# A change to a kernel

A Trainium2 kernel in raw Bass. Each change is traced through the code before it is run; then its result is given, and at the end why.

## The inputs

From the reference program:

~~~python
kernel_name = 'mk_conv_preact_d2_conv_nchw256_r2_2fc7af'
~~~

The reference program's inputs, by name, type and shape:

~~~text
x: float32 [4, 128, 48, 48]
L0_conv_w_offset: float32 [27, 128, 3, 3]
L0_conv_b_offset: float32 [27]
L0_conv_w_conv: float32 [128, 128, 3, 3]
L0_conv_b_conv: float32 [128]
L0_conv_gamma: float32 [128]
L0_conv_beta: float32 [128]
L1_conv_weight: float32 [128, 128, 3, 3]
L1_conv_bias: float32 [128]
~~~

## The kernel

This version passes the check below.

~~~python
import concourse.bass as bass
from concourse import mybir
from contextlib import ExitStack
F32 = mybir.dt.float32
I32 = mybir.dt.int32
ALU = mybir.AluOpType
ACT = mybir.ActivationFunctionType
P = 128
B, H, W = 4, 48, 48
HW = H * W
TAPS = 9
PW = W + 2
TILES = 3
CP = TILES * P
ROWS = CP // W
CHUNKS = HW // CP
PAIRS = CHUNKS // 2
ALL = B * CHUNKS
GROUP = 4
EPS = 1e-5
TT = 20
TG = 4
LEAD = 64
TABLE = LEAD + TT * P
ROUND = 12582912.0
NEWTON = 3
RSTEPS = 3 + 3 * NEWTON
LERPS = 3 * TILES
def build(nc, x_d, woff_d, wconv_d, w1_d, boff_d, par_d, grid_d, out_d):
    tables = [nc.dram_tensor(f"corner_table{b}", [TABLE, 4 * P], F32, kind="Internal").ap() for b in range(B)]
    with ExitStack() as ctx:
        def sb(name, shape, dt=F32):
            return ctx.enter_context(nc.sbuf_tensor(name, shape, dt))
        def ps(name):
            return ctx.enter_context(nc.psum_tensor(name, [P, 512], F32))
        def sem(name):
            return ctx.enter_context(nc.semaphore(name))
        x = sb("x", [P, B * HW])
        o = sb("o", [P, B * HW])
        xn = sb("xn", [P, B * PW, PW])
        xt = sb("xt", [P, 52 * PW])
        tok = sb("tok", [P, TT, P])
        g = sb("g", [P, TAPS, TILES, 4, P])
        acc = sb("acc", [P, 3, TILES, P])
        cols = sb("cols", [P, 2, CP])
        woff = sb("woff", [P, TAPS, 27])
        wconv = sb("wconv", [P, TAPS, P])
        w1 = tok[:, 0:TAPS, :]
        boff = sb("boff", [27, 1])
        par = sb("par", [P, 5])
        grid = sb("grid", [P, CHUNKS, TILES, 18])
        ident = sb("ident", [P, P])
        gavg = sb("gavg", [P, P])
        om = sb("om", [27, CP])
        mask = sb("mask", [P, TILES, 9])
        pos = sb("pos", [P, TILES, 18])
        low = sb("low", [P, TILES, 18])
        frac = sb("frac", [P, TILES, 18])
        rest = sb("rest", [P, TILES, 18])
        my = sb("my", [P, 2, TILES, 9])
        idxf = sb("idxf", [P, TILES, 9])
        idx = sb("idx", [P, 2, TILES, 9], I32)
        wt = sb("wt", [P, 2, 4, TILES, 9])
        bst = sb("bst", [P, CHUNKS, 6])
        mv = sb("mv", [P, 2])
        dev = sb("dev", [P, 2])
        gn = sb("gn", [P, 2 * B, 2])
        ost = sb("ost", [P, ALL, 6])
        omv = sb("omv", [P, 2])
        rq = sb("rq", [P, 3])
        bna = sb("bna", [P, 4])
        OM, OT, TP0, TP1, CO0, CO1, PT0, PT1 = (ps(n) for n in ("OM", "OT", "TP0", "TP1", "CO0", "CO1", "PT0", "PT1"))
        TP, CO, PT = (TP0, TP1), (CO0, CO1), (PT0, PT1)
        ST = OT[:, 500:502]
        x0a_in, x0b_in, xr_in, wo_in, wc_in, w1_in, gr_in = (sem(n) for n in ("x0a_in", "x0b_in", "xr_in", "wo_in", "wc_in", "w1_in", "gr_in"))
        consts = sem("consts")
        st = sem("st")
        dv = sem("dv")
        gm_done = sem("gm_done")
        gn_ready = sem("gn_ready")
        mvr = sem("mvr")
        xt_ready = sem("xt_ready")
        xn_ready = sem("xn_ready")
        tok_turned = sem("tok_turned")
        tok_ready = sem("tok_ready")
        ends = sem("ends")
        tabled = sem("tabled")
        om_ready = sem("om_ready")
        om_copied = sem("om_copied")
        om_turned = sem("om_turned")
        mask_ready = sem("mask_ready")
        idx_ready = sem("idx_ready")
        gathered = [sem(f"gathered{k}") for k in range(TAPS)]
        scaled = sem("scaled")
        lerped = sem("lerped")
        turned = sem("turned")
        copied = sem("copied")
        conved = sem("conved")
        out_copied = sem("out_copied")
        granted = sem("granted")
        passed = sem("passed")
        ix = sem("ix")
        rs = sem("rs")
        ostat = sem("ostat")
        warm = sem("warm")
        bn_ready = sem("bn_ready")
        relued = sem("relued")
        summed = sem("summed")
        normed = sem("normed")
        conv1 = sem("conv1")
        fin = sem("fin")
        stored = sem("stored")
        block = ctx.enter_context(nc.Block())
        def interior(t, row, rows):
            return t[:, bass.ds(row, rows), 1:1 + W]
        def gn_of(n, i):
            return gn[:, bass.ds(n, 1), i]
        def rows_of(t, start, n):
            return t[:, bass.ds(start, n)].rearrange("p (r w) -> p r w", w=W)
        def alone(eng):
            eng.sem_inc(passed, 1)
        @block.sync
        def _(sp):
            sp.sem_inc(scaled, TAPS * TILES)
            sp.sem_inc(lerped, TAPS * LERPS)
            sp.sem_inc(turned, TAPS)
            sp.sem_inc(copied, TAPS)
            sp.sem_inc(conved, TAPS)
            sp.sem_inc(out_copied, 2)
            sp.sem_inc(fin, 2)
            sp.sem_inc(granted, 1)
            sp.dma_start(x[:, 0:HW // 2], x_d[:, 0, 0:HW // 2]).then_inc(x0a_in, 16)
            sp.dma_start(x[:, HW // 2:HW], x_d[:, 0, HW // 2:]).then_inc(x0b_in, 16)
            sp.dma_start(woff[:], woff_d).then_inc(wo_in, 16)
            sp.dma_start(boff[:], boff_d).then_inc(wo_in, 16)
            sp.dma_start(grid[:], grid_d).then_inc(gr_in, 16)
            sp.dma_start(x[:, HW:].rearrange("p (b n) -> p b n", b=B - 1), x_d[:, 1:B]).then_inc(xr_in, 16)
            sp.dma_start(wconv[:], wconv_d).then_inc(wc_in, 16)
            sp.dma_start(par[:], par_d).then_inc(wc_in, 16)
            sp.wait_ge(consts, 11)
            zeros = acc[0:LEAD].rearrange("p a t c -> p (a t c)")[:, 0:4 * P]
            for b in range(B):
                sp.dma_start(tables[b][0:LEAD], zeros).then_inc(ends, 16)
                sp.dma_start(tables[b][TABLE - LEAD:TABLE], zeros).then_inc(ends, 16)
            sp.wait_ge(ends, 2 * B * 16)
            for b in range(B):
                for j in range(TT // TG):
                    sp.wait_ge(tok_ready, b * (TT // TG) + (j + 1))
                    for q in range(4):
                        shift = PW * (q // 2) + q % 2
                        row = LEAD + j * TG * P - shift
                        dst = tables[b][row:row + TG * P, q * P:(q + 1) * P]
                        sp.dma_start(dst.rearrange("(t p) c -> p t c", p=P), tok[:, j * TG:(j + 1) * TG, :]).then_inc(tabled, 16)
            sp.wait_ge(tabled, B * 16 * TT)
            sp.dma_start(w1, w1_d).then_inc(w1_in, 16)
            with sp.Fori(0, B * PAIRS) as i:
                sp.wait_ge(fin, 2 * i + 4)
                sp.dma_start(out_d[:, bass.ds(i * (2 * CP), 2 * CP)], x[:, bass.ds(i * (2 * CP), 2 * CP)]).then_inc(stored, 16)
            sp.wait_ge(stored, 16 * B * PAIRS)
        @block.gpsimd
        def _(pl):
            xn4 = xn[:].rearrange("p (b r) w -> p b r w", b=B)
            xt3 = xt[:].rearrange("p (r w) -> p r w", w=PW)
            pl.memset(xt3[:, 0:1], 0.0).then_inc(consts, 1)
            pl.memset(xt3[:, 1 + H:], 0.0).then_inc(consts, 1)
            pl.memset(xt3[:, 1:1 + H, 0:PW:PW - 1], 0.0).then_inc(consts, 1)
            pl.memset(xn4[:, :, 0:PW:PW - 1, :], 0.0).then_inc(consts, 1)
            pl.memset(xn4[:, :, 1:1 + H, 0:PW:PW - 1], 0.0).then_inc(consts, 1)
            pl.memset(acc[:], 0.0).then_inc(consts, 1)
            pl.memset(ident[:], 0.0).then_inc(consts, 1)
            pl.memset(gavg[:], 1.0 / GROUP).then_inc(consts, 1)
            pl.wait_ge(consts, 8)
            pl.affine_select(out=ident[:], in_=ident[:], compare_op=ALU.not_equal, fill=1.0, base=0,
                             pattern=[[-1, P]], channel_multiplier=1).then_inc(consts, 1)
            gv = gavg[:].rearrange("p (a b) -> p a b", b=GROUP)
            pl.affine_select(out=gv, in_=gv, compare_op=ALU.is_ge, fill=0.0, base=0,
                             pattern=[[-GROUP, P // GROUP], [0, GROUP]], channel_multiplier=1).then_inc(consts, 1)
            pl.wait_ge(consts, 10)
            pl.affine_select(out=gv, in_=gv, compare_op=ALU.is_ge, fill=0.0, base=GROUP - 1,
                             pattern=[[GROUP, P // GROUP], [0, GROUP]], channel_multiplier=-1).then_inc(consts, 1)
            for b in range(B):
                pl.wait_ge(tabled, (b + 1) * (16 * TT))
                with pl.Fori(0, PAIRS) as i:
                    for par2 in range(2):
                        c = 2 * i + (b * CHUNKS + par2)
                        pl.wait_ge(idx_ready, c + 1)
                        for k in range(TAPS):
                            pl.wait_ge(lerped, c * (TAPS * LERPS) + (k + 1) * LERPS)
                            alone(pl)
                            for t in range(TILES):
                                pl.indirect_dma_start(
                                    out=g[:, k, t].rearrange("p q c -> p (q c)"), out_offset=None, in_=tables[b],
                                    in_offset=bass.IndirectOffsetOnAxis(ap=idx[:, par2, t, k:k + 1], axis=0),
                                ).then_inc(gathered[k], 16)
        @block.tensor
        def _(pe):
            def group_stats(n):
                pe.wait_ge(mvr, 2 * n + 1)
                nc.tensor.matmul(ST[:, 0:1], gavg[:], mv[:, 0:1], start=True, stop=True).then_inc(gm_done, 1)
                pe.wait_ge(mvr, 2 * n + 2)
                nc.tensor.matmul(ST[:, 1:2], gavg[:], dev[:, 1:2], start=True, stop=True).then_inc(gm_done, 1)
            def turn_image(b):
                pe.wait_ge(xt_ready, b + 1)
                for j in range(TT // TG):
                    if j >= 2:
                        pe.wait_ge(tok_ready, b * (TT // TG) + (j - 1))
                    for t in range(TG):
                        n = (j * TG + t) * P
                        last = nc.tensor.transpose(PT[j % 2][:, t * P:(t + 1) * P], xt[:, n:n + P], ident[:])
                    last.then_inc(tok_turned, 1)
            def offset_conv(row, taps=range(TAPS)):
                for k in taps:
                    last = nc.tensor.matmul(OM[0:27, 0:CP], woff[:, k, :],
                                            xn[:, bass.ds(row + k // 3, ROWS), k % 3:k % 3 + W],
                                            start=(k == 0), stop=(k == TAPS - 1))
                if taps[-1] == TAPS - 1:
                    last.then_inc(om_ready, 1)
            def turn_offsets(n):
                pe.wait_ge(om_copied, n + 1)
                alone(pe)
                for t in range(TILES):
                    last = nc.tensor.transpose(OT[:, 32 * t:32 * t + 27], om[:, t * P:(t + 1) * P], ident[0:27, 0:27])
                last.then_inc(om_turned, 1)
            def conv_tap(c, k, par2):
                pe.wait_ge(copied, c * TAPS + (TAPS + k + 1))
                nc.tensor.matmul(CO[par2][:, 0:CP], wconv[:, k, :], cols[:, (par2 + k) % 2, :],
                                 start=(k == 0), stop=(k == TAPS - 1)).then_inc(conved, 1)
            def chunk(c, par2, row, drain, ahead):
                for k in range(TAPS):
                    if ahead and k < 3:
                        offset_conv(row, range(3 * k, 3 * k + 3))
                    if drain and k == 0:
                        conv_tap(c - 1, TAPS - 1, 1 - par2)
                    pe.wait_ge(lerped, c * (TAPS * LERPS) + (TAPS * LERPS + (k + 1) * LERPS))
                    pe.wait_ge(copied, c * TAPS + (TAPS + k - 1))
                    for t in range(TILES):
                        last = nc.tensor.transpose(TP[(par2 + k) % 2][:, t * P:(t + 1) * P], acc[:, k % 3, t, :], ident[:])
                    last.then_inc(turned, 1)
                    if k == 1:
                        pe.wait_ge(out_copied, c + 1)
                    if k:
                        conv_tap(c, k - 1, par2)
                    if ahead and k == 3:
                        turn_offsets(c + 1)
            pe.wait_ge(consts, 11)
            group_stats(0)
            turn_image(0)
            pe.wait_ge(wo_in, 32)
            pe.wait_ge(xn_ready, 1)
            offset_conv(0)
            turn_offsets(0)
            with pe.Fori(1, B) as b:
                group_stats(b)
            pe.wait_ge(wc_in, 32)
            pe.wait_ge(granted, 1)
            chunk(0, 0, ROWS, False, True)
            with pe.Fori(0, B - 1) as b:
                turn_image(b + 1)
                pe.wait_ge(xn_ready, b + 2)
                alone(pe)
                with pe.Fori(0, PAIRS - 1) as i:
                    c = b * CHUNKS + 2 * i
                    chunk(c + 1, 1, b * PW + i * (2 * ROWS) + 2 * ROWS, True, True)
                    chunk(c + 2, 0, b * PW + i * (2 * ROWS) + 3 * ROWS, True, True)
                c = b * CHUNKS + (CHUNKS - 1)
                chunk(c, 1, (b + 1) * PW, True, True)
                chunk(c + 1, 0, (b + 1) * PW + ROWS, True, True)
            with pe.Fori(0, PAIRS - 1) as i:
                c = 2 * i + (B - 1) * CHUNKS
                chunk(c + 1, 1, i * (2 * ROWS) + ((B - 1) * PW + 2 * ROWS), True, True)
                chunk(c + 2, 0, i * (2 * ROWS) + ((B - 1) * PW + 3 * ROWS), True, True)
            chunk(ALL - 1, 1, None, True, False)
            conv_tap(ALL - 1, TAPS - 1, 1)
            def layer1_chunk(c, par2, row, normed_chunks):
                pe.wait_ge(normed, normed_chunks)
                pe.wait_ge(fin, c + 1)
                for k in range(TAPS):
                    last = nc.tensor.matmul(CO[par2][:, 0:CP], w1[:, k, :],
                                            xn[:, bass.ds(row + k // 3, ROWS), k % 3:k % 3 + W],
                                            start=(k == 0), stop=(k == TAPS - 1))
                last.then_inc(conv1, 1)
            def layer1(b, ahead):
                c = b * CHUNKS
                layer1_chunk(c, 0, b * PW, c + 2)
                layer1_chunk(c + 1, 1, b * PW + ROWS, c + 3)
                if ahead:
                    group_stats(b + (B + 1))
                with pe.Fori(1, PAIRS - 1) as i:
                    c = b * CHUNKS + 2 * i
                    layer1_chunk(c, 0, b * PW + i * (2 * ROWS), c + 2)
                    layer1_chunk(c + 1, 1, b * PW + i * (2 * ROWS) + ROWS, c + 3)
                layer1_chunk(b * CHUNKS + CHUNKS - 2, 0, b * PW + (CHUNKS - 2) * ROWS, b * CHUNKS + CHUNKS)
                layer1_chunk(b * CHUNKS + CHUNKS - 1, 1, b * PW + (CHUNKS - 1) * ROWS, b * CHUNKS + CHUNKS)
            pe.wait_ge(w1_in, 16)
            group_stats(B)
            with pe.Fori(0, B - 1) as b:
                layer1(b, True)
            layer1(B - 1, False)
        @block.scalar
        def _(act):
            def norm_xn(b):
                act.wait_ge(gn_ready, b + 1)
                nc.scalar.activation(interior(xn, b * PW + 1, H), rows_of(x, b * HW, HW), ACT.Identity,
                                     scale=gn_of(b, 0), bias=gn_of(b, 1)).then_inc(xn_ready, 1)
            def copy_tok(b):
                act.wait_ge(tabled, b * (16 * TT))
                copy_tok_banks(b)
            def copy_tok_banks(b):
                for j in range(TT // TG):
                    act.wait_ge(tok_turned, b * (TT // TG) + (j + 1))
                    nc.scalar.activation(tok[:, j * TG:(j + 1) * TG, :].rearrange("p t c -> p (t c)"), PT[j % 2][:], ACT.Copy).then_inc(tok_ready, 1)
            def copy_offsets(n):
                act.wait_ge(om_ready, n + 1)
                nc.scalar.activation(om[:], OM[0:27, 0:CP], ACT.Identity, bias=boff[:]).then_inc(om_copied, 1)
            def masks(n):
                act.wait_ge(om_turned, n + 1)
                nc.scalar.activation(mask[:], OT[:, 0:96].rearrange("p (t n) -> p t n", n=32)[:, :, 18:27], ACT.Sigmoid).then_inc(mask_ready, 1)
            def copy_cols(c, k, par2):
                act.wait_ge(turned, c * TAPS + (TAPS + k + 1))
                act.wait_ge(conved, c * TAPS + (TAPS + k - 1))
                nc.scalar.activation(cols[:, (par2 + k) % 2, :], TP[(par2 + k) % 2][:, 0:CP], ACT.Copy).then_inc(copied, 1)
            def copy_out(c, par2):
                act.wait_ge(conved, c * TAPS + 2 * TAPS)
                nc.scalar.activation(o[:, bass.ds(c * CP, CP)], CO[par2][:, 0:CP], ACT.Identity, bias=par[:, 0:1]).then_inc(out_copied, 1)
            def chunk(c, par2, drain, ahead):
                act.wait_ge(idx_ready, c + 1)
                for k in range(TAPS):
                    act.wait_ge(gathered[k], c * (16 * TILES) + 16 * TILES)
                    act.wait_ge(turned, c * TAPS + (TAPS + k - 2))
                    for t in range(TILES):
                        nc.scalar.activation(acc[:, k % 3, t, :], g[:, k, t, 0, :], ACT.Copy,
                                             scale=wt[:, par2, 0, t, k:k + 1]).then_inc(scaled, 1)
                    if drain and k == 0:
                        copy_cols(c - 1, TAPS - 1, 1 - par2)
                    if drain and k == 1:
                        copy_out(c - 1, 1 - par2)
                    if k:
                        copy_cols(c, k - 1, par2)
                    if ahead and k == 3:
                        copy_offsets(c + 1)
                    if ahead and k == 4:
                        masks(c + 1)
            act.wait_ge(consts, 11)
            nc.scalar.activation(mask[:], acc[:, 0, :, 0:9], ACT.Sigmoid).then_inc(warm, 1)
            act.wait_ge(x0b_in, 16)
            norm_xn(0)
            copy_tok_banks(0)
            act.wait_ge(wo_in, 32)
            copy_offsets(0)
            masks(0)
            act.wait_ge(granted, 1)
            act.wait_ge(wc_in, 32)
            act.wait_ge(xr_in, 16)
            chunk(0, 0, False, True)
            with act.Fori(0, B - 1) as b:
                norm_xn(b + 1)
                copy_tok(b + 1)
                with act.Fori(0, PAIRS) as i:
                    chunk(b * CHUNKS + 2 * i + 1, 1, True, True)
                    chunk(b * CHUNKS + 2 * i + 2, 0, True, True)
            with act.Fori(0, PAIRS - 1) as i:
                chunk(2 * i + ((B - 1) * CHUNKS + 1), 1, True, True)
                chunk(2 * i + ((B - 1) * CHUNKS + 2), 0, True, True)
            chunk(ALL - 1, 1, True, False)
            copy_cols(ALL - 1, TAPS - 1, 1)
            copy_out(ALL - 1, 1)
            act.wait_ge(bn_ready, 1)
            with act.Fori(0, B) as b:
                with act.Fori(0, CHUNKS) as j:
                    s = b * HW + j * CP
                    nc.scalar.activation(o[:, bass.ds(s, CP)], o[:, bass.ds(s, CP)], ACT.Relu, scale=bna[:, 0:1], bias=bna[:, 1:2]).then_inc(relued, 1)
                act.wait_ge(gn_ready, b + (B + 1))
                with act.Fori(0, CHUNKS) as j:
                    nc.scalar.activation(interior(xn, b * PW + j * ROWS + 1, ROWS), rows_of(x, b * HW + j * CP, CP), ACT.Identity,
                                         scale=gn_of(b + B, 0), bias=gn_of(b + B, 1)).then_inc(normed, 1)
        @block.vector
        def _(dve):
            def rsqrt(n, out, var):
                done = [0]
                def step(ins):
                    done[0] += 1
                    ins.then_inc(rs, 1)
                    dve.wait_ge(rs, n * RSTEPS + done[0])
                v, y, t = rq[:, 0:1], rq[:, 1:2], rq[:, 2:3]
                step(nc.vector.tensor_scalar(v, var, EPS, None, ALU.add))
                step(nc.vector.tensor_scalar(t.bitcast(I32), v.bitcast(I32), 1, None, ALU.arith_shift_right))
                step(nc.vector.tensor_scalar(y.bitcast(I32), t.bitcast(I32), -1.0, float(0x5F3759DF), ALU.mult, ALU.add))
                for i in range(NEWTON):
                    step(nc.vector.tensor_tensor(t, y, y, ALU.mult))
                    step(nc.vector.scalar_tensor_tensor(t, t, -0.5, v, ALU.mult, ALU.mult))
                    step(nc.vector.scalar_tensor_tensor(out if i == NEWTON - 1 else y, t, 1.5, y, ALU.add, ALU.mult))
            def group_norm(n, s0, nr):
                dve.wait_ge(st, s0)
                alone(dve)
                nc.vector.bn_aggr(mv[:], bst[:].rearrange("p a b -> p (a b)")).then_inc(mvr, 1)
                dve.wait_ge(gm_done, 2 * n + 1)
                dve.wait_ge(mvr, 2 * n + 1)
                nc.vector.tensor_tensor(dev[:, 0:1], mv[:, 0:1], ST[:, 0:1], ALU.subtract).then_inc(dv, 1)
                dve.wait_ge(dv, n + 1)
                nc.vector.scalar_tensor_tensor(dev[:, 1:2], dev[:, 0:1], dev[:, 0:1], mv[:, 1:2], ALU.mult, ALU.add).then_inc(mvr, 1)
                dve.wait_ge(gm_done, 2 * n + 2)
                rsqrt(nr, gn_of(n, 0), ST[:, 1:2])
                nc.vector.scalar_tensor_tensor(gn_of(n, 1), ST[:, 0:1], -1.0, gn_of(n, 0), ALU.mult, ALU.mult).then_inc(gn_ready, 1)
            def statistics(b):
                s0 = b * CHUNKS
                for j in range(CHUNKS):
                    if isinstance(b, int) and j == CHUNKS // 2:
                        dve.wait_ge(x0b_in, 16)
                    nc.vector.bn_stats(bst[:, j, :], x[:, bass.ds(b * HW + j * CP, CP)]).then_inc(st, 1)
                group_norm(b, s0 + CHUNKS, b)
            def norm_xt(b):
                dve.wait_ge(gn_ready, b + 1)
                nc.vector.tensor_scalar(xt[:].rearrange("p (r w) -> p r w", w=PW)[:, 1:1 + H, 1:1 + W], rows_of(x, b * HW, HW),
                                        gn_of(b, 0), gn_of(b, 1), ALU.mult, ALU.add).then_inc(xt_ready, 1)
            STEPS = 14
            def indices(n, j, par2):
                done = [0]
                def step(ins):
                    done[0] += 1
                    ins.then_inc(ix, 1)
                    dve.wait_ge(ix, n * STEPS + done[0])
                dve.wait_ge(mask_ready, n + 1)
                ot = OT[:, 0:96].rearrange("p (t n) -> p t n", n=32)
                step(nc.vector.tensor_tensor(pos[:], ot[:, :, 0:18], grid[:, j] if isinstance(j, int) else grid[:, bass.ds(j, 1)].rearrange("p a t n -> p (a t) n"), ALU.add))
                step(nc.vector.tensor_scalar(pos[:], pos[:], -1.0, float(H), ALU.max, ALU.min))
                step(nc.vector.tensor_scalar(low[:], pos[:], -0.5, ROUND, ALU.add, ALU.add))
                step(nc.vector.tensor_scalar(low[:], low[:], -ROUND, -1.0, ALU.add, ALU.max))
                step(nc.vector.tensor_scalar(low[:], low[:], float(H - 1), None, ALU.min))
                step(nc.vector.tensor_tensor(frac[:], pos[:], low[:], ALU.subtract))
                step(nc.vector.tensor_scalar(rest[:], frac[:], -1.0, 1.0, ALU.mult, ALU.add))
                step(nc.vector.scalar_tensor_tensor(idxf[:], low[:, :, 0:9], float(PW), low[:, :, 9:18], ALU.mult, ALU.add))
                nc.vector.tensor_scalar(idx[:, par2], idxf[:], float(LEAD + PW + 1), None, ALU.add).then_inc(ix, 1)
                done[0] += 1
                nc.vector.tensor_tensor(my[:, 0], mask[:], rest[:, :, 0:9], ALU.mult).then_inc(ix, 1)
                done[0] += 1
                step(nc.vector.tensor_tensor(my[:, 1], mask[:], frac[:, :, 0:9], ALU.mult))
                for q in range(4):
                    last = nc.vector.tensor_tensor(wt[:, par2, q], my[:, q // 2], (frac if q % 2 else rest)[:, :, 9:18], ALU.mult)
                    if q < 3:
                        last.then_inc(ix, 1)
                        done[0] += 1
                last.then_inc(idx_ready, 1)
                assert done[0] == STEPS
            def out_statistics(c):
                dve.wait_ge(out_copied, c + 3)
                nc.vector.bn_stats(ost[:, bass.ds(c, 1), :].rearrange("p a n -> p (a n)"), o[:, bass.ds(c * CP, CP)]).then_inc(ostat, 1)
            def chunk(c, par2, nj, drain, ahead):
                for k in range(TAPS):
                    dve.wait_ge(gathered[k], c * (16 * TILES) + 16 * TILES)
                    for q in range(1, 4):
                        for t in range(TILES):
                            if q == 1:
                                dve.wait_ge(scaled, c * (TAPS * TILES) + (TAPS * TILES + k * TILES + t + 1))
                            else:
                                dve.wait_ge(lerped, c * (TAPS * LERPS) + (TAPS * LERPS + k * LERPS + (q - 2) * TILES + t + 1))
                            a = acc[:, k % 3, t, :]
                            nc.vector.scalar_tensor_tensor(a, g[:, k, t, q, :], wt[:, par2, q, t, k:k + 1], a,
                                                           ALU.mult, ALU.add).then_inc(lerped, 1)
                    if drain and k == 2:
                        out_statistics(c - 1)
                    if ahead and k == 4:
                        indices(c + 1, nj, 1 - par2)
            dve.wait_ge(x0a_in, 16)
            statistics(0)
            dve.wait_ge(consts, 11)
            norm_xt(0)
            dve.wait_ge(gr_in, 16)
            indices(0, 0, 0)
            dve.wait_ge(xr_in, 16)
            with dve.Fori(1, B) as b:
                statistics(b)
            dve.wait_ge(granted, 1)
            chunk(0, 0, 1, False, True)
            with dve.Fori(0, B - 1) as b:
                dve.wait_ge(tok_turned, (b + 1) * (TT // TG))
                norm_xt(b + 1)
                with dve.Fori(0, PAIRS - 1) as i:
                    chunk(b * CHUNKS + 2 * i + 1, 1, 2 * i + 2, True, True)
                    chunk(b * CHUNKS + 2 * i + 2, 0, 2 * i + 3, True, True)
                chunk(b * CHUNKS + (CHUNKS - 1), 1, 0, True, True)
                chunk(b * CHUNKS + CHUNKS, 0, 1, True, True)
            with dve.Fori(0, PAIRS - 1) as i:
                chunk(2 * i + ((B - 1) * CHUNKS + 1), 1, 2 * i + 2, True, True)
                chunk(2 * i + ((B - 1) * CHUNKS + 2), 0, 2 * i + 3, True, True)
            chunk(ALL - 1, 1, None, True, False)
            out_statistics(ALL - 1)
            dve.wait_ge(ostat, ALL)
            dve.wait_ge(wc_in, 32)
            nc.vector.bn_aggr(omv[:], ost[:].rearrange("p a b -> p (a b)")).then_inc(ostat, 1)
            dve.wait_ge(ostat, ALL + 1)
            rsqrt(B, bna[:, 2:3], omv[:, 1:2])
            dve.wait_ge(rs, (B + 1) * RSTEPS)
            nc.vector.tensor_tensor(bna[:, 0:1], bna[:, 2:3], par[:, 1:2], ALU.mult).then_inc(ostat, 1)
            dve.wait_ge(ostat, ALL + 2)
            nc.vector.tensor_tensor(bna[:, 2:3], omv[:, 0:1], bna[:, 0:1], ALU.mult).then_inc(ostat, 1)
            dve.wait_ge(ostat, ALL + 3)
            nc.vector.tensor_tensor(bna[:, 1:2], par[:, 2:3], bna[:, 2:3], ALU.subtract).then_inc(bn_ready, 1)
            def residual(b):
                s0 = b * CHUNKS + B * CHUNKS
                with dve.Fori(0, CHUNKS) as j:
                    n = b * CHUNKS + j
                    dve.wait_ge(relued, n + 1)
                    xs = x[:, bass.ds(n * CP, CP)]
                    nc.vector.tensor_tensor(xs, xs, o[:, bass.ds(n * CP, CP)], ALU.add).then_inc(summed, 1)
                    dve.wait_ge(summed, n + 1)
                    nc.vector.bn_stats(bst[:, bass.ds(j, 1), :].rearrange("p a n -> p (a n)"), xs).then_inc(st, 1)
                group_norm(b + B, s0 + CHUNKS, b + (B + 1))
            def finish(b):
                with dve.Fori(0, PAIRS) as i:
                    for par2 in range(2):
                        c = b * CHUNKS + 2 * i + par2
                        dve.wait_ge(conv1, c + 1)
                        xs = x[:, bass.ds(c * CP, CP)]
                        nc.vector.scalar_tensor_tensor(xs, CO[par2][:, 0:CP], par[:, 3:4], xs, ALU.add, ALU.add).then_inc(fin, 1)
            residual(0)
            with dve.Fori(0, B - 1) as b:
                dve.wait_ge(normed, (b + 1) * CHUNKS)
                alone(dve)
                residual(b + 1)
                finish(b)
            finish(B - 1)
_LAYOUT = "weights with input channels first; offsets as 9 dy, 9 dx, 9 mask rows"
def kernel(x, L0_conv_w_offset, L0_conv_b_offset, L0_conv_w_conv, L0_conv_b_conv, L0_conv_gamma, L0_conv_beta,
           L1_conv_weight, L1_conv_bias):
    import numpy as np
    import concourse.bacc as bacc
    from concourse.bass_utils import run_bass_kernel_spmd as run
    def taps_first(w):
        return np.ascontiguousarray(np.transpose(w, (1, 2, 3, 0))).reshape(P, TAPS, w.shape[0])
    order = [2 * k for k in range(9)] + [2 * k + 1 for k in range(9)] + list(range(18, 27))
    n = np.arange(HW).reshape(CHUNKS * TILES, P).T
    k = np.arange(TAPS)
    gy = (n // W)[:, :, None] + (k // 3 - 1)[None, None, :]
    gx = (n % W)[:, :, None] + (k % 3 - 1)[None, None, :]
    grid = np.concatenate([gy, gx], axis=2).astype(np.float32).reshape(P, CHUNKS, TILES, 18)
    arrays = {
        "x_dram": np.ascontiguousarray(np.transpose(np.asarray(x), (1, 0, 2, 3))).reshape(P, B, HW),
        "woff_dram": taps_first(np.asarray(L0_conv_w_offset)[order]),
        "wconv_dram": taps_first(np.asarray(L0_conv_w_conv)),
        "w1_dram": taps_first(np.asarray(L1_conv_weight)),
        "boff_dram": np.ascontiguousarray(np.asarray(L0_conv_b_offset)[order]).reshape(27, 1),
        "par_dram": np.ascontiguousarray(np.stack([np.asarray(v) for v in (
            L0_conv_b_conv, L0_conv_gamma, L0_conv_beta, L1_conv_bias, L1_conv_bias)], axis=1)),
        "grid_dram": grid,
    }
    nc = bacc.Bacc("TRN2", target_bir_lowering=False, num_devices=1)
    aps = [nc.dram_tensor(name, a.shape, F32, kind="ExternalInput").ap() for name, a in arrays.items()]
    out = nc.dram_tensor("out_dram", (P, B * HW), F32, kind="ExternalOutput").ap()
    build(nc, *aps, out)
    r = run(nc, [arrays], core_ids=[0])
    y = r.results[0]["out_dram"].reshape(P, B, H, W)
    return np.ascontiguousarray(np.transpose(y, (1, 0, 2, 3)))
~~~

## The check

Each version is built for the chip and then run in the instruction-level simulator with its race detector on. The run must end, and the outputs must be finite and agree with the reference within bounds. A version can fail by a data race, a semaphore race, a deadlock, NaN or inf, wrong values, a read of memory that it has not written, or a refusal by the build. The simulator fills memory that was never written with NaN and refuses most reads of bytes that still belong to an earlier tile.

## Change 1, to the kernel above

~~~diff
--- before.py
+++ after.py
@@ -26,6 +26,12 @@
 NEWTON = 3
 RSTEPS = 3 + 3 * NEWTON
 LERPS = 3 * TILES
+BANDS = 4
+BR = H // BANDS
+BP = BR * W
+HB = BP // 2
+HALF = W // 2
+MIX = 4
 def build(nc, x_d, woff_d, wconv_d, w1_d, boff_d, par_d, grid_d, out_d):
     tables = [nc.dram_tensor(f"corner_table{b}", [TABLE, 4 * P], F32, kind="Internal").ap() for b in range(B)]
     with ExitStack() as ctx:
@@ -41,11 +47,14 @@
         xt = sb("xt", [P, 52 * PW])
         tok = sb("tok", [P, TT, P])
         g = sb("g", [P, TAPS, TILES, 4, P])
+        mixed = g[:].rearrange("p k t q c -> p (k t q c)")[:, 0:MIX * PW * HALF].rearrange("p (m r w) -> p m r w", m=MIX, w=HALF)
         acc = sb("acc", [P, 3, TILES, P])
         cols = sb("cols", [P, 2, CP])
         woff = sb("woff", [P, TAPS, 27])
         wconv = sb("wconv", [P, TAPS, P])
         w1 = tok[:, 0:TAPS, :]
+        w1_rows = w1.rearrange("p (y x) c -> p y x c", x=3)
+        w_plus, w_minus, w_outer = tok[:, 9:12, :], tok[:, 12:15, :], tok[:, 15:18, :]
         boff = sb("boff", [27, 1])
         par = sb("par", [P, 5])
         grid = sb("grid", [P, CHUNKS, TILES, 18])
@@ -61,7 +70,7 @@
         idxf = sb("idxf", [P, TILES, 9])
         idx = sb("idx", [P, 2, TILES, 9], I32)
         wt = sb("wt", [P, 2, 4, TILES, 9])
-        bst = sb("bst", [P, CHUNKS, 6])
+        bst = sb("bst", [P, 2 * BANDS, 6])
         mv = sb("mv", [P, 2])
         dev = sb("dev", [P, 2])
         gn = sb("gn", [P, 2 * B, 2])
@@ -71,7 +80,8 @@
         bna = sb("bna", [P, 4])
         OM, OT, TP0, TP1, CO0, CO1, PT0, PT1 = (ps(n) for n in ("OM", "OT", "TP0", "TP1", "CO0", "CO1", "PT0", "PT1"))
         TP, CO, PT = (TP0, TP1), (CO0, CO1), (PT0, PT1)
-        ST = OT[:, 500:502]
+        ST0, ST1 = OT[:, 500:502], OM[:, 500:502]
+        MX = ((OM, OT, TP0, TP1), (CO0, CO1, PT0, PT1))
         x0a_in, x0b_in, xr_in, wo_in, wc_in, w1_in, gr_in = (sem(n) for n in ("x0a_in", "x0b_in", "xr_in", "wo_in", "wc_in", "w1_in", "gr_in"))
         consts = sem("consts")
         st = sem("st")
@@ -104,10 +114,14 @@
         ostat = sem("ostat")
         warm = sem("warm")
         bn_ready = sem("bn_ready")
+        w_mixed = sem("w_mixed")
         relued = sem("relued")
-        summed = sem("summed")
+        added = sem("added")
         normed = sem("normed")
+        mixed0 = sem("mixed0")
+        mixed_ready = sem("mixed_ready")
         conv1 = sem("conv1")
+        unmixed = sem("unmixed")
         fin = sem("fin")
         stored = sem("stored")
         block = ctx.enter_context(nc.Block())
@@ -117,6 +131,13 @@
             return gn[:, bass.ds(n, 1), i]
         def rows_of(t, start, n):
             return t[:, bass.ds(start, n)].rearrange("p (r w) -> p r w", w=W)
+        def mix(eng, b, h, m):
+            first, rows = (0, BR + 2) if h == 0 else (h * BR + 2, BR)
+            src = xn[:, bass.ds(b * PW + first, rows), :]
+            d0, d2 = src[:, :, 0:W:2], src[:, :, 2:PW:2]
+            d1, d3 = src[:, :, 1:W:2], src[:, :, 3:PW:2]
+            p, q, op = ((d0, d2, ALU.subtract), (d1, d2, ALU.add), (d2, d1, ALU.subtract), (d1, d3, ALU.subtract))[m]
+            return eng.tensor_tensor(mixed[:, m, first:first + rows, :], p, q, op)
         def alone(eng):
             eng.sem_inc(passed, 1)
         @block.sync
@@ -127,7 +148,8 @@
             sp.sem_inc(copied, TAPS)
             sp.sem_inc(conved, TAPS)
             sp.sem_inc(out_copied, 2)
-            sp.sem_inc(fin, 2)
+            sp.sem_inc(fin, 4)
+            sp.sem_inc(conv1, MIX * BANDS)
             sp.sem_inc(granted, 1)
             sp.dma_start(x[:, 0:HW // 2], x_d[:, 0, 0:HW // 2]).then_inc(x0a_in, 16)
             sp.dma_start(x[:, HW // 2:HW], x_d[:, 0, HW // 2:]).then_inc(x0b_in, 16)
@@ -153,10 +175,10 @@
                         sp.dma_start(dst.rearrange("(t p) c -> p t c", p=P), tok[:, j * TG:(j + 1) * TG, :]).then_inc(tabled, 16)
             sp.wait_ge(tabled, B * 16 * TT)
             sp.dma_start(w1, w1_d).then_inc(w1_in, 16)
-            with sp.Fori(0, B * PAIRS) as i:
-                sp.wait_ge(fin, 2 * i + 4)
-                sp.dma_start(out_d[:, bass.ds(i * (2 * CP), 2 * CP)], x[:, bass.ds(i * (2 * CP), 2 * CP)]).then_inc(stored, 16)
-            sp.wait_ge(stored, 16 * B * PAIRS)
+            with sp.Fori(0, B * BANDS) as i:
+                sp.wait_ge(fin, 2 * i + 6)
+                sp.dma_start(out_d[:, bass.ds(i * BP, BP)], x[:, bass.ds(i * BP, BP)]).then_inc(stored, 16)
+            sp.wait_ge(stored, 16 * B * BANDS)
         @block.gpsimd
         def _(pl):
             xn4 = xn[:].rearrange("p (b r) w -> p b r w", b=B)
@@ -192,13 +214,35 @@
                                     out=g[:, k, t].rearrange("p q c -> p (q c)"), out_offset=None, in_=tables[b],
                                     in_offset=bass.IndirectOffsetOnAxis(ap=idx[:, par2, t, k:k + 1], axis=0),
                                 ).then_inc(gathered[k], 16)
+            def add(b):
+                for j in range(BANDS):
+                    pl.wait_ge(relued, b * BANDS + (j + 1))
+                    xs = x[:, bass.ds(b * HW + j * BP, BP)]
+                    pl.tensor_tensor(xs, xs, o[:, bass.ds(b * HW + j * BP, BP)], ALU.add).then_inc(added, 1)
+            def mix_band(b, h):
+                pl.wait_ge(normed, b * BANDS + (h + 1))
+                pl.wait_ge(conv1, MIX * (b * BANDS + min(h + 2, BANDS)))
+                for m in range(MIX):
+                    mix(pl, b, h, m).then_inc(mixed_ready, 1)
+            add(0)
+            with pl.Fori(0, B - 1) as b:
+                for h in range(1, BANDS):
+                    mix_band(b, h)
+                add(b + 1)
+                mix_band(b + 1, 0)
+            for h in range(1, BANDS):
+                mix_band(B - 1, h)
         @block.tensor
         def _(pe):
-            def group_stats(n):
+            def group_mean(n, ST):
                 pe.wait_ge(mvr, 2 * n + 1)
                 nc.tensor.matmul(ST[:, 0:1], gavg[:], mv[:, 0:1], start=True, stop=True).then_inc(gm_done, 1)
+            def group_var(n, ST):
                 pe.wait_ge(mvr, 2 * n + 2)
                 nc.tensor.matmul(ST[:, 1:2], gavg[:], dev[:, 1:2], start=True, stop=True).then_inc(gm_done, 1)
+            def group_stats(n):
+                group_mean(n, ST0)
+                group_var(n, ST0)
             def turn_image(b):
                 pe.wait_ge(xt_ready, b + 1)
                 for j in range(TT // TG):
@@ -271,31 +315,33 @@
                 chunk(c + 2, 0, i * (2 * ROWS) + ((B - 1) * PW + 3 * ROWS), True, True)
             chunk(ALL - 1, 1, None, True, False)
             conv_tap(ALL - 1, TAPS - 1, 1)
-            def layer1_chunk(c, par2, row, normed_chunks):
-                pe.wait_ge(normed, normed_chunks)
-                pe.wait_ge(fin, c + 1)
-                for k in range(TAPS):
-                    last = nc.tensor.matmul(CO[par2][:, 0:CP], w1[:, k, :],
-                                            xn[:, bass.ds(row + k // 3, ROWS), k % 3:k % 3 + W],
-                                            start=(k == 0), stop=(k == TAPS - 1))
-                last.then_inc(conv1, 1)
-            def layer1(b, ahead):
-                c = b * CHUNKS
-                layer1_chunk(c, 0, b * PW, c + 2)
-                layer1_chunk(c + 1, 1, b * PW + ROWS, c + 3)
-                if ahead:
-                    group_stats(b + (B + 1))
-                with pe.Fori(1, PAIRS - 1) as i:
-                    c = b * CHUNKS + 2 * i
-                    layer1_chunk(c, 0, b * PW + i * (2 * ROWS), c + 2)
-                    layer1_chunk(c + 1, 1, b * PW + i * (2 * ROWS) + ROWS, c + 3)
-                layer1_chunk(b * CHUNKS + CHUNKS - 2, 0, b * PW + (CHUNKS - 2) * ROWS, b * CHUNKS + CHUNKS)
-                layer1_chunk(b * CHUNKS + CHUNKS - 1, 1, b * PW + (CHUNKS - 1) * ROWS, b * CHUNKS + CHUNKS)
-            pe.wait_ge(w1_in, 16)
-            group_stats(B)
+            def layer1_band(n, h, first, stats=None):
+                pe.wait_ge(fin, 2 * n + 2)
+                for m in range(MIX):
+                    if first:
+                        pe.wait_ge(mixed0, m + 1)
+                    else:
+                        pe.wait_ge(mixed_ready, MIX * n + (m + 1 - MIX))
+                    for ky in range(3):
+                        w = (w1_rows[:, ky, 0], w_plus[:, ky], w_minus[:, ky], w1_rows[:, ky, 2])[m]
+                        r = h * BR + ky
+                        last = nc.tensor.matmul(MX[h % 2][m][:, 0:HB], w, mixed[:, m, r:r + BR, :], start=(ky == 0), stop=(ky == 2))
+                    last.then_inc(conv1, 1)
+                    if stats is not None and m == 0:
+                        group_mean(stats, ST1)
+                    if stats is not None and m == 1:
+                        group_var(stats, ST1)
+            pe.wait_ge(w_mixed, 4)
+            group_mean(B, ST1)
+            group_var(B, ST1)
+            layer1_band(0, 0, True)
             with pe.Fori(0, B - 1) as b:
-                layer1(b, True)
-            layer1(B - 1, False)
+                layer1_band(b * BANDS + 1, 1, False)
+                layer1_band(b * BANDS + 2, 2, False, b + (B + 1))
+                layer1_band(b * BANDS + 3, 3, False)
+                layer1_band(b * BANDS + 4, 0, False)
+            for h in range(1, BANDS):
+                layer1_band((B - 1) * BANDS + h, h, False)
         @block.scalar
         def _(act):
             def norm_xn(b):
@@ -365,14 +411,21 @@
             copy_cols(ALL - 1, TAPS - 1, 1)
             copy_out(ALL - 1, 1)
             act.wait_ge(bn_ready, 1)
-            with act.Fori(0, B) as b:
-                with act.Fori(0, CHUNKS) as j:
-                    s = b * HW + j * CP
-                    nc.scalar.activation(o[:, bass.ds(s, CP)], o[:, bass.ds(s, CP)], ACT.Relu, scale=bna[:, 0:1], bias=bna[:, 1:2]).then_inc(relued, 1)
+            def relu(b):
+                for j in range(BANDS):
+                    ob = o[:, bass.ds(b * HW + j * BP, BP)]
+                    nc.scalar.activation(ob, ob, ACT.Relu, scale=bna[:, 0:1], bias=bna[:, 1:2]).then_inc(relued, 1)
+            def normalise(b):
                 act.wait_ge(gn_ready, b + (B + 1))
-                with act.Fori(0, CHUNKS) as j:
-                    nc.scalar.activation(interior(xn, b * PW + j * ROWS + 1, ROWS), rows_of(x, b * HW + j * CP, CP), ACT.Identity,
-                                         scale=gn_of(b + B, 0), bias=gn_of(b + B, 1)).then_inc(normed, 1)
+                for h in range(BANDS):
+                    first, last = (h * BR + 1 if h else 0), min((h + 1) * BR + 1, H)
+                    nc.scalar.activation(interior(xn, b * PW + first + 1, last - first), rows_of(x, b * HW + first * W, (last - first) * W),
+                                         ACT.Identity, scale=gn_of(b + B, 0), bias=gn_of(b + B, 1)).then_inc(normed, 1)
+            relu(0)
+            with act.Fori(0, B - 1) as b:
+                normalise(b)
+                relu(b + 1)
+            normalise(B - 1)
         @block.vector
         def _(dve):
             def rsqrt(n, out, var):
@@ -389,10 +442,11 @@
                     step(nc.vector.tensor_tensor(t, y, y, ALU.mult))
                     step(nc.vector.scalar_tensor_tensor(t, t, -0.5, v, ALU.mult, ALU.mult))
                     step(nc.vector.scalar_tensor_tensor(out if i == NEWTON - 1 else y, t, 1.5, y, ALU.add, ALU.mult))
-            def group_norm(n, s0, nr):
+            def aggregate(s0, slots):
                 dve.wait_ge(st, s0)
                 alone(dve)
-                nc.vector.bn_aggr(mv[:], bst[:].rearrange("p a b -> p (a b)")).then_inc(mvr, 1)
+                nc.vector.bn_aggr(mv[:], bst[:, 0:slots].rearrange("p a b -> p (a b)")).then_inc(mvr, 1)
+            def group_norm(n, nr, ST):
                 dve.wait_ge(gm_done, 2 * n + 1)
                 dve.wait_ge(mvr, 2 * n + 1)
                 nc.vector.tensor_tensor(dev[:, 0:1], mv[:, 0:1], ST[:, 0:1], ALU.subtract).then_inc(dv, 1)
@@ -407,7 +461,8 @@
                     if isinstance(b, int) and j == CHUNKS // 2:
                         dve.wait_ge(x0b_in, 16)
                     nc.vector.bn_stats(bst[:, j, :], x[:, bass.ds(b * HW + j * CP, CP)]).then_inc(st, 1)
-                group_norm(b, s0 + CHUNKS, b)
+                aggregate(s0 + CHUNKS, CHUNKS)
+                group_norm(b, b, ST0)
             def norm_xt(b):
                 dve.wait_ge(gn_ready, b + 1)
                 nc.vector.tensor_scalar(xt[:].rearrange("p (r w) -> p r w", w=PW)[:, 1:1 + H, 1:1 + W], rows_of(x, b * HW, HW),
@@ -482,6 +537,13 @@
             with dve.Fori(0, PAIRS - 1) as i:
                 chunk(2 * i + ((B - 1) * CHUNKS + 1), 1, 2 * i + 2, True, True)
                 chunk(2 * i + ((B - 1) * CHUNKS + 2), 0, 2 * i + 3, True, True)
+            dve.wait_ge(w1_in, 16)
+            nc.vector.tensor_scalar(w_outer, w1_rows[:, :, 0], 0.5, None, ALU.mult).then_inc(w_mixed, 1)
+            dve.wait_ge(w_mixed, 1)
+            nc.vector.scalar_tensor_tensor(w_outer, w1_rows[:, :, 2], 0.5, w_outer, ALU.mult, ALU.add).then_inc(w_mixed, 1)
+            dve.wait_ge(w_mixed, 2)
+            nc.vector.scalar_tensor_tensor(w_plus, w1_rows[:, :, 1], 0.5, w_outer, ALU.mult, ALU.add).then_inc(w_mixed, 1)
+            nc.vector.scalar_tensor_tensor(w_minus, w1_rows[:, :, 1], -0.5, w_outer, ALU.mult, ALU.add).then_inc(w_mixed, 1)
             chunk(ALL - 1, 1, None, True, False)
             out_statistics(ALL - 1)
             dve.wait_ge(ostat, ALL)
@@ -495,30 +557,44 @@
             nc.vector.tensor_tensor(bna[:, 2:3], omv[:, 0:1], bna[:, 0:1], ALU.mult).then_inc(ostat, 1)
             dve.wait_ge(ostat, ALL + 3)
             nc.vector.tensor_tensor(bna[:, 1:2], par[:, 2:3], bna[:, 2:3], ALU.subtract).then_inc(bn_ready, 1)
-            def residual(b):
-                s0 = b * CHUNKS + B * CHUNKS
-                with dve.Fori(0, CHUNKS) as j:
-                    n = b * CHUNKS + j
-                    dve.wait_ge(relued, n + 1)
-                    xs = x[:, bass.ds(n * CP, CP)]
-                    nc.vector.tensor_tensor(xs, xs, o[:, bass.ds(n * CP, CP)], ALU.add).then_inc(summed, 1)
-                    dve.wait_ge(summed, n + 1)
-                    nc.vector.bn_stats(bst[:, bass.ds(j, 1), :].rearrange("p a n -> p (a n)"), xs).then_inc(st, 1)
-                group_norm(b + B, s0 + CHUNKS, b + (B + 1))
-            def finish(b):
-                with dve.Fori(0, PAIRS) as i:
-                    for par2 in range(2):
-                        c = b * CHUNKS + 2 * i + par2
-                        dve.wait_ge(conv1, c + 1)
-                        xs = x[:, bass.ds(c * CP, CP)]
-                        nc.vector.scalar_tensor_tensor(xs, CO[par2][:, 0:CP], par[:, 3:4], xs, ALU.add, ALU.add).then_inc(fin, 1)
-            residual(0)
+            def sums(b):
+                for j in range(BANDS):
+                    dve.wait_ge(added, b * BANDS + (j + 1))
+                    for i in range(2):
+                        nc.vector.bn_stats(bst[:, 2 * j + i, :], x[:, bass.ds(b * HW + j * BP + i * HB, HB)]).then_inc(st, 1)
+                aggregate(b * (2 * BANDS) + (B * CHUNKS + 2 * BANDS), 2 * BANDS)
+            def finish(n, h):
+                pairs = x[:, bass.ds(n * BP, BP)].rearrange("p (i two) -> p i two", two=2)
+                even, odd = pairs[:, :, 0], pairs[:, :, 1]
+                m0, m1, m2, m3 = (t[:, 0:HB] for t in MX[h % 2])
+                s = n * 4
+                dve.wait_ge(conv1, MIX * n + (2 + MIX * BANDS))
+                nc.vector.scalar_tensor_tensor(even, m1, par[:, 3:4], even, ALU.add, ALU.add).then_inc(unmixed, 1)
+                nc.vector.scalar_tensor_tensor(odd, m1, par[:, 3:4], odd, ALU.add, ALU.add).then_inc(unmixed, 1)
+                dve.wait_ge(unmixed, s + 1)
+                nc.vector.tensor_tensor(even, even, m0, ALU.add).then_inc(unmixed, 1)
+                dve.wait_ge(conv1, MIX * n + (3 + MIX * BANDS))
+                dve.wait_ge(unmixed, s + 2)
+                nc.vector.tensor_tensor(odd, odd, m2, ALU.subtract).then_inc(unmixed, 1)
+                dve.wait_ge(unmixed, s + 3)
+                nc.vector.tensor_tensor(even, even, m2, ALU.add).then_inc(fin, 1)
+                dve.wait_ge(conv1, MIX * n + (4 + MIX * BANDS))
+                dve.wait_ge(unmixed, s + 4)
+                nc.vector.tensor_tensor(odd, odd, m3, ALU.subtract).then_inc(fin, 1)
+            sums(0)
+            group_norm(B, B + 1, ST1)
+            dve.wait_ge(normed, 1)
+            for m in range(MIX):
+                mix(nc.vector, 0, 0, m).then_inc(mixed0, 1)
             with dve.Fori(0, B - 1) as b:
-                dve.wait_ge(normed, (b + 1) * CHUNKS)
-                alone(dve)
-                residual(b + 1)
-                finish(b)
-            finish(B - 1)
+                finish(b * BANDS, 0)
+                sums(b + 1)
+                finish(b * BANDS + 1, 1)
+                group_norm(b + (B + 1), b + (B + 2), ST1)
+                finish(b * BANDS + 2, 2)
+                finish(b * BANDS + 3, 3)
+            for h in range(BANDS):
+                finish((B - 1) * BANDS + h, h)
 _LAYOUT = "weights with input channels first; offsets as 9 dy, 9 dx, 9 mask rows"
 def kernel(x, L0_conv_w_offset, L0_conv_b_offset, L0_conv_w_conv, L0_conv_b_conv, L0_conv_gamma, L0_conv_beta,
            L1_conv_weight, L1_conv_bias):
~~~

### Trace

1. The diff, hunk by hunk.
- Constants: BANDS=4, BR=12, BP=576, HB=288, HALF=24, MIX=4.
- `mixed`: a view over `g`, 4*50*24=4800 elements of 9*3*4*128=13824.
- `w1_rows`, `w_plus`, `w_minus`, `w_outer`: `tok` slots 0-8, 9-11, 12-14, 15-17 of 20.
- `bst`: 6 slots become 8. `ST1` is in OM columns 500-501. `MX` gives four banks per band parity.
- Semaphores: `w_mixed`, `added`, `mixed0`, `mixed_ready`, `unmixed`; `summed` goes.
- SP: `fin` preset 4, `conv1` preset 16, stores per band.
- Pool: residual add and mixing. PE: `layer1_band`. ACT: `relu`/`normalise`. DVE: weight mixing, `sums`, `finish`.

2. Arithmetic. m0 = (d0-d2)·w0, m1 = (d1+d2)·w_plus, m2 = (d2-d1)·w_minus, m3 = (d1-d3)·w2, with w_plus = (w0+w1+w2)/2 and w_minus = (w0-w1+w2)/2. Even = m0+m1+m2 and odd = m1-m2-m3, which is Winograd F(2,3). `finish` adds m1+bias to both, m0 and m2 to even, and subtracts m2 and m3 from odd. The values are right. Slices: 0:48:2, 2:50:2, 1:48:2 and 3:50:2 each have 24 entries.

3. Weights: `dve.wait_ge(w1_in, 16)` sits before chunk ALL-1. The SP load of `w1` follows `tabled` 4*16*20=1280, so all reads of `tok` by table DMAs are done. The last `tabled` depends on `copy_tok(3)`, traced by ACT in outer trip b=2 before its chunks; nothing there needs DVE's last chunk. No cycle. The mixes write tok 9-17, whose table reads are finished. `w_plus` and `w_minus` follow w_mixed 2; the first two steps are separated by waits. PE waits w_mixed 4: all four increments are needed. `w_mixed` waits at 1 and 2 are on a single engine's ordered increments.

4. The `conv1` and `fin` presets. `conv1` 16 is added by SP at the start; PE adds later. `finish` n waits 4n+18, 4n+19, 4n+20: m0,m1 then m2 then m3 of band n. Band 0: 18 means m0 and m1 done. PE increments in order. SP's increment is long before the PE's: SP must go on to load woff, and PE waits on `wo_in`, so it is ordered. For `fin`, preset 4, DVE adds 2 per band: `pe.wait_ge(fin, 2n+2)`: n=0 needs 2, n=1 needs 4, n=2 needs 6, meaning band 0 finished. Parity banks are h%2, so band n reuses those of n-2. Correct. SP store i waits 2i+6, band i finished.

5. Does `fin` on even and odd count completion of both writes? The last two DVE ops both increment `fin`, and full count 2 per band is required. The earlier reads, m0 and m1 among them, are closed by unmixed s+3 and s+4 before. `unmixed`: per band even(m1)=1, odd(m1)=2, even(m0)=3, odd(m2)=4. Waits s+1, s+2, s+3, s+4 with s=4n match these. Across bands x regions differ.

6. Bank use at the start of layer 1: MX[0] covers OM, OT, TP0, TP1; MX[1] covers CO0, CO1, PT0, PT1. Band 0 writes OM columns 0-287 after group stats in OM 500-501. Is ST1 still being read by DVE when band 0 writes OM? `layer1_band(0,0,True)` waits mixed0 1, which follows normed 1, which follows gn_ready B+1, the last ST1 reader. Closed. TP0/TP1 last reads: copy_cols by ACT before bn_ready. Band 1 writes CO0, CO1: copy_out precedes bn_ready.

7. Stats in a loop: `layer1_band(b*4+2, 2, False, b+5)` uses MX[0], so m=0 writes OM, then `group_mean` writes OM[:,500]. Its `start=True` clears bits over the whole bank, but the m0 group is already complete; data stays. Then DVE's `group_norm(b+5)` reads ST1 in bank OM, while PE writes m=1 into OT, m=2 TP0, m=3 TP1, different banks. `group_var` writes OM 501 after mvr 2n+2, which follows DVE's read of ST[:,0:1] by dv. Good. DVE order: finish(4b), sums(b+1), finish(4b+1), group_norm, finish(4b+2).

8. DVE reads of ST1 column 0 in the final step of `group_norm`, before PE next writes OM: band 4b+4 waits fin 2(4b+4)+2=8b+10, meaning 4b+3 bands complete, up to band 4b+2, which DVE runs after group_norm. Closed. And DVE reads of m0 in OM by finish(4b) while PE writes OM for band 4b+2: wait fin closes this. The group_mean in OM for band 4b+2 comes after that.

9. Deadlock check in the loop. PE band 4b+2 after m=0 waits mvr for sums(b+1) aggregate. sums(b+1) needs `added` for image b+1, from Pool `add(b+1)`, which Pool issues after mix_band(b,1..3). mix_band(b,3) waits conv1 4*(4b+min(5,4))=16b+16, and normed 4b+4.
 With the preset of 16, conv1 = 16 + 4*(bands done). mix_band(b,h) wait for h=1: 4(4b+3)=16b+12; b=0 passes at once; b=1: 28 means 3 bands done. h=2 and 3: 16b+16, meaning 4b bands done, i.e. all of image b-1. So Pool does not wait for PE's band 4b+2. No cycle: Pool mix bands 1-3, add(b+1), then sums.
 DVE sums(1) sits after finish(0), which needs band 0, whose mixes come from DVE. PE band 1 waits mixed_ready 4n+m+1-4 = 1 for n=1, m=0; fin 4 is the preset. PE band 2 waits fin 6, finish(0). Then stats wait mvr: DVE sums(1) aggregate, which precedes finish(1). Next PE gm_done, group_norm, finish(2) wants conv1 4*2+18=26; PE m=1 comes after group_mean, and group_var after m=1. Moves on.
 mix_band(b+1,0) waits conv1 4*(4(b+1)+2)=16b+24: 4b+2 bands done (band 4b+1), and normed 4b+5, by ACT after gn_ready b+6, so after PE's stats. Fine.

10. WAR on `mixed`. mix_band(b+1,0) overwrites rows 0-13. The readers of those in image b are band 0 (rows 0-13) and band 1 (rows 12-25). Bands done = 4b+2, both of them. Closed. h=1 of image b+1 overwrites rows 14-25: readers band 1 and band 2 (rows 24-37); 3 bands of image b done. h=2 rows 26-37: bands 2, 3; 4 done. h=3 rows 38-49: band 3; 4 done. RAW: band h reads rows to 12h+13, written by mixes up to h. mixed_ready counts: n=1,m needs m+1; each m waits for the latest mix of that m, and earlier bands are included provided Pool increments are in order. Pool cores each may run on, so is completion in order? An instruction completes when all eight cores are done, and each core takes instructions in sequence, so N+1 cannot complete before N.

11. `mixed` over `g`: g's last readers are ACT `scaled` and DVE lerps of chunk ALL-1. DVE mix(0,0) follows normed, after all. Pool mixes wait normed. Race-detector order: normed from ACT after gn_ready after DVE. Closed. Is `mixed` row range 0-13 by DVE (band 0, image 0) ordered before Pool's mix_band(1,0)? conv1 shows PE read it, which waited mixed0. PE reads of rows 12,13 in band 1 follow.

12. `normed` regions and xn. normalise h: h=0 rows 0-12 (13), h=1 13-24, h=2 25-36, h=3 37-47. mix h=0 reads padded rows 0-13, image rows up to 12: covered. h=1 rows 14-25, image rows 13-24: covered. h=3 rows 38-49, padding 49 zero. Count 13+12+12+11=48. WAR on xn: earlier readers were offset_conv, all done. Each image has its own xn. normed reads x of image b while `finish` writes x of image b in place: finish(4b) writes rows 0-11, while ACT normalise h=1 reads rows 13-24, h=0 done (mixed0 or mixed_ready imply normed). finish(band h) is after mix h, after normed h+1, covering rows to 12h+12. Closed.

13. x also read by DVE bn_stats, same engine; aggregate waits st: b=0 gives 24+8=32. st earlier total 24. Next 40. Are the stats reads done before finish? Yes by that wait. `bst` rewritten by sums(b+1) while the earlier bn_aggr may read it: group_norm waits mvr 2n+1. Closed. mv and dev for the next image: sums(b+1)'s aggregate writes `mv` after group_norm of image b; PE reads are closed by gm_done 2n+2, and mv's variance read by the dev op is closed through mvr→PE→gm_done.

14. rsqrt slots: n=0..3 for images, B for bna, then nr = B+1 (n=B) and b+6 for n=b+5: consecutive. The trailing wait of rsqrt closes step RSTEPS.

15. Pool `add`: relued 4b+j+1; reads o, writes x for image b+1, which `finish(b)` does not touch. Two-input f32 tensor_tensor on Pool in SBUF is legal, as is subtract. Pool mix reading xn after ACT, same core lanes. x bands stored by SP come after fin. relu(b+1) writes o in place; o's last read by out_statistics was before bn_ready (ostat ALL).

16. PSUM operands in `finish`: in0 m1 in PSUM, in1 even in SBUF: one PSUM input. `tensor_tensor(even, even, m0)` has one too. Matmul: moving [128,12,24] = 288 columns, output 288. Weights `w1_rows[:, ky, 0]` is [128,128], fine. DVE m1 reads OT (conv1 18) while PE writes TP0 and TP1; m2 after 19, m3 after 20. In band 4b+2, `group_mean` runs after m=0 increments conv1 and `group_var` after m=1: finish(4b+2) reads OM's m0 only after group_norm, which waited gm_done for both. Closed. Bank OM also holds no read by ACT.

17. SBUF: bst grows 48 bytes. The sum in bytes: x, o 36864 each =73728; xn 200*50*4=40000; xt 10400; tok 10240; g 55296; acc 4608; cols 3072; woff 972; wconv 4608; grid 1296; ident, gavg 1024; om 1536; small ones about 4 KiB. Total near 209-211 thousand, against about 208 KiB, so bytes matter: the listed sum is 73728+40000+10400+10240+55296+4608+3072+972+4608+1296+1024+1536=206780. Small: boff 4, par 20, mask 108, pos/low/frac/rest 864, my 216, idxf 108, idx 216, wt 864, bst 192, mv 8, dev 8, gn 64, ost 24*6*4=576, omv 8, rq 12, bna 16 = 3284. Total 210064, about 2,800 below the limit. Padding of some 30 tensors to 32 bytes adds under 1 KiB. Fits.

18. The stale-count question: `gm_done` and `conv1` waits on DVE at the last images. finish(12..15): conv1 max 16+64=80 = 4*15+20. Pool's final mixes b=3: h=1 conv1 4*15=60, 11 bands done; fine. SP's last wait: fin 36 = 4+32. stored 16*16. Engine order of `conv1` preset versus Pool's first wait, 12: Pool's `normed` wait comes first, so the preset is ordered. fin likewise.

19. Weighing: no fault found. The riskiest new access is the statistics matmul into OM during band 4b+2, closed by `pe.wait_ge(fin, 2 * n + 2)` and the `gm_done` waits in `group_norm`. Next is the Pool overwrite of `mixed`, closed by the `conv1` wait with `min(h + 2, BANDS)`. The forecast is a pass.

Verdict before the run: it passes the check (chance of passing: 84 in 100).

### Result

The version passed the check.

## Why change 1 passed

A near version failed with a data race:

~~~text
PsumBankConflict: PSUM bank conflict (core 0): DVE READ(OT) and the earlier PE WRITE(OT) both use PSUM bank 1, partitions 0-31, and nothing orders them: the earlier instruction is PE instruction #1273 and engine DVE is only synchronized with PE instructions through #1270.
Prior Instruction I-2968 :  PE Matmult out=[dt.float32@OT_set:[[512, 128], [1, 288]]] in=[dt.float32@g_set+1824:[[13824, 128], [1, 288]], dt.float32@tok_set+1408:[[2560, 128], [1, 128]]] start_tensor_calc=False stop_tensor_calc=True tile_size=(128, 128) tile_position=(0, 0)  update:S[conv1]++1
[cut]
~~~

From that version to this one (the hunks that bear on the fault; 2 others are left out):

~~~diff
--- before.py
+++ after.py
@@ -81,5 +81,5 @@
         OM, OT, TP0, TP1, CO0, CO1, PT0, PT1 = (ps(n) for n in ("OM", "OT", "TP0", "TP1", "CO0", "CO1", "PT0", "PT1"))
         TP, CO, PT = (TP0, TP1), (CO0, CO1), (PT0, PT1)
-        ST = OT[:, 500:502]
+        ST0, ST1 = OT[:, 500:502], OM[:, 500:502]
         MX = ((OM, OT, TP0, TP1), (CO0, CO1, PT0, PT1))
         x0a_in, x0b_in, xr_in, wo_in, wc_in, w1_in, gr_in = (sem(n) for n in ("x0a_in", "x0b_in", "xr_in", "wo_in", "wc_in", "w1_in", "gr_in"))
@@ -235,13 +235,13 @@
         @block.tensor
         def _(pe):
-            def group_mean(n):
+            def group_mean(n, ST):
                 pe.wait_ge(mvr, 2 * n + 1)
                 nc.tensor.matmul(ST[:, 0:1], gavg[:], mv[:, 0:1], start=True, stop=True).then_inc(gm_done, 1)
-            def group_var(n):
+            def group_var(n, ST):
                 pe.wait_ge(mvr, 2 * n + 2)
                 nc.tensor.matmul(ST[:, 1:2], gavg[:], dev[:, 1:2], start=True, stop=True).then_inc(gm_done, 1)
             def group_stats(n):
-                group_mean(n)
-                group_var(n)
+                group_mean(n, ST0)
+                group_var(n, ST0)
             def turn_image(b):
                 pe.wait_ge(xt_ready, b + 1)
@@ -329,10 +329,10 @@
                     last.then_inc(conv1, 1)
                     if stats is not None and m == 0:
-                        group_mean(stats)
+                        group_mean(stats, ST1)
                     if stats is not None and m == 1:
-                        group_var(stats)
+                        group_var(stats, ST1)
             pe.wait_ge(w_mixed, 4)
-            group_mean(B)
-            group_var(B)
+            group_mean(B, ST1)
+            group_var(B, ST1)
             layer1_band(0, 0, True)
             with pe.Fori(0, B - 1) as b:
@@ -447,5 +447,5 @@
                 alone(dve)
                 nc.vector.bn_aggr(mv[:], bst[:, 0:slots].rearrange("p a b -> p (a b)")).then_inc(mvr, 1)
-            def group_norm(n, nr):
+            def group_norm(n, nr, ST):
                 dve.wait_ge(gm_done, 2 * n + 1)
                 dve.wait_ge(mvr, 2 * n + 1)
@@ -591,5 +591,5 @@
                 sums(b + 1)
                 finish(b * BANDS + 1, 1)
-                group_norm(b + (B + 1), b + (B + 2))
+                group_norm(b + (B + 1), b + (B + 2), ST1)
                 finish(b * BANDS + 2, 2)
                 finish(b * BANDS + 3, 3)
~~~

The place most likely to break is where the group statistics are squeezed into band 4b+2. After `group_mean` signals `gm_done`, DVE reads `ST[:, 0:1]` while PE goes straight on to the m=1 matmuls, which write `OT`. `ST1 = OM[:, 500:502]` keeps that read in another bank. PE's next `OM` write is `group_var`, held by `pe.wait_ge(mvr, 2 * n + 2)`, which DVE raises after the read. Later reads overlap only m=2 and m=3 in `TP0` and `TP1`, or band 4b+3 in `MX[1]`. Band 4b+4 returns to `OM` only at fin 8b+10, after `finish` of band 4b+2 and so after `group_norm`.

In the near version `ST` was `OT[:, 500:502]`. The message's matmul is m=1, ky=2, h=2: g offset 1824 = 1200 + 26*24, tok offset 1408 = 11*128. DVE was synchronised through #1270, likely `group_mean`, three PE instructions before #1273. The DVE read is likely the `dev[:, 0:1]` subtract; its instruction is cut off.

The rule is the message's, and the Trainium skill's PSUM page agrees: two engines may not use one bank and quadrant at once, even at disjoint columns. The initial statistics still use `OT`, but no band matmul runs then.

On a chip. No chip run of this version is shown, and a pass in the simulator leaves that open.

The trace in hindsight. The forecast was right. Step 7 decided it: `group_mean` sits in `OM` while m=1 goes to `OT`, and `group_var` waits for `mvr`; step 8 adds the fin 8b+10 wait before `OM` is reused.

One false step: 16, "Bank OM also holds no read by ACT". `copy_offsets` reads `OM[0:27, 0:CP]` on ACT; the conclusion stands, since the last such read comes before `bn_ready` and so before layer 1.

The SBUF total (210064, about 2,800 below the limit), the `conv1` end value 80 and the `fin` end value 36 recount correctly. The pass settles the space sum, by the build, and, for the simulator, the deadlock question of step 9.

To carry over. When small statistics matmuls are interleaved with a sequence that fills several PSUM banks, check which bank the producer writes next while the reader is still on the statistics, and compare banks, not columns.
